# Moving the first layernorm's row scaling for the routed rows from GpSimd to ScalarE, with a precomputed per-row shift and re-planned semaphore counts

A Trainium2 kernel in raw Bass, reviewed for correctness before it was run.

## The reference

~~~python
import numpy as np
import jax
import jax.numpy as jnp
def _softmax(x, axis=-1):
    return jax.nn.softmax(x, axis=axis)
def _gelu(x):
    return jax.nn.gelu(x, approximate=True)
def _silu(x):
    return jax.nn.silu(x)
def _sigmoid(x):
    return jax.nn.sigmoid(x)
def _layernorm(x, axis=-1, eps=1e-05):
    m = jnp.mean(x, axis=axis, keepdims=True)
    v = jnp.var(x, axis=axis, keepdims=True)
    return (x - m) / jnp.sqrt(v + eps)
def _scatter_add(tgt, idx, src, axis=0):
    return tgt.at[idx].add(src)
def _segment_sum(src, seg, n):
    return jax.ops.segment_sum(src, seg, n)
kernel_name = 'mk_seq_postln_d1_jaxref_r8_889007'
def setup_inputs(seed: int=0):
    np.random.seed(seed)
    _w = jnp.asarray
    def _L0_attn_setup():
        import jax, jax.numpy as jnp
        import numpy as np
        D_MODEL = 128
        N_HEADS = 16
        LAMBDA = 0.5
        EPS = 1e-09
        key = jax.random.key(seed)
        ks = jax.random.split(key, 5)
        B, L, D = (2, 256, D_MODEL)
        scale = 1.0 / np.sqrt(D)
        return {'x': jax.random.normal(ks[0], (B, L, D), dtype=jnp.float32), 'Wq': jax.random.normal(ks[1], (D, D), dtype=jnp.float32) * scale, 'bq': jnp.zeros((D,), dtype=jnp.float32), 'Wk': jax.random.normal(ks[2], (D, D), dtype=jnp.float32) * scale, 'bk': jnp.zeros((D,), dtype=jnp.float32), 'Wv': jax.random.normal(ks[3], (D, D), dtype=jnp.float32) * scale, 'bv': jnp.zeros((D,), dtype=jnp.float32), 'Wo': jax.random.normal(ks[4], (D, D), dtype=jnp.float32) * scale, 'bo': jnp.zeros((D,), dtype=jnp.float32)}
    _L0_attn_in = _L0_attn_setup()
    def _L0_ffn_setup():
        import jax, jax.numpy as jnp
        import numpy as np
        JITTER_EPS = 0.01
        def phi_routing(logits, jitter_eps=JITTER_EPS):
            m, sel = jax.lax.top_k(logits, 2)
            T, E = logits.shape
            m1 = m[:, :1]
            factor1 = jnp.maximum(jnp.abs(logits), m1)
            mask1 = (m1 - logits) / factor1 > 2.0 * jitter_eps
            p1 = jax.nn.softmax(jnp.where(mask1, -jnp.inf, logits), axis=-1)
            mult1 = jnp.take_along_axis(p1, sel[:, :1], axis=-1)
            m2 = m[:, 1:2]
            factor2 = jnp.maximum(jnp.abs(logits), m2)
            mask2 = (m2 - logits) / factor2 > 2.0 * jitter_eps
            drop_top1 = jnp.arange(E)[None, :] == sel[:, :1]
            p2 = jax.nn.softmax(jnp.where(mask2 | drop_top1, -jnp.inf, logits), axis=-1)
            mult2 = jnp.take_along_axis(p2, sel[:, 1:2], axis=-1)
            return (jnp.concatenate([mult1, mult2], axis=-1), sel)
        key = jax.random.key(seed)
        k = jax.random.split(key, 5)
        B, S, H, F, E = (1, 64, 128, 512, 8)
        return {'hidden_states': jax.random.normal(k[0], (B, S, H), jnp.float32), 'gate_w': jax.random.normal(k[1], (E, H), jnp.float32) * 0.02, 'w1': jax.random.normal(k[2], (E, F, H), jnp.float32) * 0.02, 'w2': jax.random.normal(k[3], (E, H, F), jnp.float32) * 0.02, 'w3': jax.random.normal(k[4], (E, F, H), jnp.float32) * 0.02}
    _L0_ffn_in = _L0_ffn_setup()
    _d = {'L0_attn_x': _L0_attn_in['x'], 'L0_attn_Wq': _L0_attn_in['Wq'], 'L0_attn_bq': _L0_attn_in['bq'], 'L0_attn_Wk': _L0_attn_in['Wk'], 'L0_attn_bk': _L0_attn_in['bk'], 'L0_attn_Wv': _L0_attn_in['Wv'], 'L0_attn_bv': _L0_attn_in['bv'], 'L0_attn_Wo': _L0_attn_in['Wo'], 'L0_attn_bo': _L0_attn_in['bo'], 'L0_ffn_gate_w': _L0_ffn_in['gate_w'], 'L0_ffn_w1': _L0_ffn_in['w1'], 'L0_ffn_w2': _L0_ffn_in['w2'], 'L0_ffn_w3': _L0_ffn_in['w3']}
    _x0 = _d['L0_attn_x']
    _d['L0_attn_x'] = jax.random.normal(jax.random.fold_in(jax.random.key(seed), 1), (16, 512, 128), dtype=_x0.dtype)
    del _x0
    return _d
def reference(L0_attn_x, L0_attn_Wq, L0_attn_bq, L0_attn_Wk, L0_attn_bk, L0_attn_Wv, L0_attn_bv, L0_attn_Wo, L0_attn_bo, L0_ffn_gate_w, L0_ffn_w1, L0_ffn_w2, L0_ffn_w3):
    def _L0_attn_ref(x, Wq, bq, Wk, bk, Wv, bv, Wo, bo):
        import jax, jax.numpy as jnp
        import numpy as np
        D_MODEL = 128
        N_HEADS = 16
        LAMBDA = 0.5
        EPS = 1e-09
        B, L, D = x.shape
        H = N_HEADS
        dk = D // H
        def heads(y):
            return y.reshape(B, L, H, dk).transpose(0, 2, 1, 3)
        Q = heads(x @ Wq.T + bq)
        K = heads(x @ Wk.T + bk)
        V = heads(x @ Wv.T + bv)
        scores = jnp.einsum('bhqd,bhkd->bhqk', Q, K) / jnp.sqrt(jnp.float32(dk))
        probs = jax.nn.softmax(scores, axis=-1)
        intervened = probs.at[:, :, :, 0].set(0.0)
        denom = jnp.clip(intervened.sum(axis=-1, keepdims=True), 1e-09, None)
        intervened = intervened / denom
        combined = probs + LAMBDA * (intervened - probs)
        attn_out = jnp.einsum('bhqk,bhkd->bhqd', combined, V)
        attn_out = attn_out.transpose(0, 2, 1, 3).reshape(B, L, D)
        return attn_out @ Wo.T + bo
    def _L0_ffn_ref(hidden_states, gate_w, w1, w2, w3):
        import jax, jax.numpy as jnp
        import numpy as np
        JITTER_EPS = 0.01
        def phi_routing(logits, jitter_eps=JITTER_EPS):
            m, sel = jax.lax.top_k(logits, 2)
            T, E = logits.shape
            m1 = m[:, :1]
            factor1 = jnp.maximum(jnp.abs(logits), m1)
            mask1 = (m1 - logits) / factor1 > 2.0 * jitter_eps
            p1 = jax.nn.softmax(jnp.where(mask1, -jnp.inf, logits), axis=-1)
            mult1 = jnp.take_along_axis(p1, sel[:, :1], axis=-1)
            m2 = m[:, 1:2]
            factor2 = jnp.maximum(jnp.abs(logits), m2)
            mask2 = (m2 - logits) / factor2 > 2.0 * jitter_eps
            drop_top1 = jnp.arange(E)[None, :] == sel[:, :1]
            p2 = jax.nn.softmax(jnp.where(mask2 | drop_top1, -jnp.inf, logits), axis=-1)
            mult2 = jnp.take_along_axis(p2, sel[:, 1:2], axis=-1)
            return (jnp.concatenate([mult1, mult2], axis=-1), sel)
        B, S, H = hidden_states.shape
        E = w1.shape[0]
        x = hidden_states.reshape(-1, H)
        logits = x @ gate_w.T
        routing_weights, selected = phi_routing(logits)
        T = x.shape[0]
        wte = jnp.zeros((T, E), x.dtype).at[jnp.arange(T)[:, None], selected].add(routing_weights)
        out = jnp.zeros_like(x)
        for e in range(E):
            h = jax.nn.silu(x @ w1[e].T) * (x @ w3[e].T)
            out = out + wte[:, e:e + 1] * (h @ w2[e].T)
        return out.reshape(B, S, H)
    x = L0_attn_x
    x = _layernorm(x + _L0_attn_ref(x, L0_attn_Wq, L0_attn_bq, L0_attn_Wk, L0_attn_bk, L0_attn_Wv, L0_attn_bv, L0_attn_Wo, L0_attn_bo), axis=-1)
    x = _layernorm(x + _L0_ffn_ref(x, L0_ffn_gate_w, L0_ffn_w1, L0_ffn_w2, L0_ffn_w3), axis=-1)
    return x
_drawn_inputs = setup_inputs
def setup_inputs(seed=0):
    import zlib
    import numpy as np
    out = dict(_drawn_inputs(seed))
    spreads = {'L0_attn_bq': (0.0, 0.756),
     'L0_attn_bk': (0.0, 0.8),
     'L0_attn_bv': (0.0, 0.1),
     'L0_attn_bo': (0.0, 0.1)}
    factors = {'L0_ffn_gate_w': 3.968, 'L0_ffn_w1': 3.481, 'L0_ffn_w2': 3.463, 'L0_ffn_w3': 3.464}
    for name, (base, spread) in spreads.items():
        noise = np.random.default_rng([zlib.crc32(name.encode()), seed]).standard_normal(out[name].shape)
        drawn = base * np.exp(spread * noise) if base else spread * noise
        out[name] = jnp.asarray(drawn.astype(out[name].dtype))
    for name, factor in factors.items():
        out[name] = (out[name] * factor).astype(out[name].dtype)
    return out
~~~

## The kernel before

This version passed the check below.

Parts that the change does not touch are left out, as marked.

~~~python
from contextlib import ExitStack
import numpy as np
import concourse.bass as bass
from concourse import mybir
P = 128
NB, L, D = 16, 512, 128
NH = 16
DK = D // NH
NT = NB * L
QC = L // P
HG = 4
NG = NH // HG
VW = 32
PARTS = 3
KR = PARTS * PARTS * DK
KPLANES = 2 * PARTS
MB = 3
MR = 2
E, F = 8, 512
FC = F // P
HALVES = 2
TK = HALVES * P
REGION = NT + TK
FULL = 2 * NT // TK - (E - 1)
TILES = FULL + (2 * NT - FULL * TK) // P + E - 1
ROUTED = NB - 3
FIRST = 2 * ROUTED * L // TK - (E - 1)
ROW = 132
SKIP = 1 << 20
IDLE = 24
EPS = 1e-5
JITTER2 = 0.02
SCALE = float(1.0 / np.sqrt(np.float32(DK)))
BIG = 3.0e38
def layer(nc, xT, x, wqT, wkT, wvT, woT, bq, bk, bv, bo, gateT, w1T, w3T, w2T, out):
    f32, bf16, i32 = mybir.dt.float32, mybir.dt.bfloat16, mybir.dt.int32
    ALU, ACT, AXX = mybir.AluOpType, mybir.ActivationFunctionType, mybir.AxisListType.X
    q_parts_d = nc.dram_tensor("q_parts_d", [2, PARTS, DK, NH * L], bf16).ap()
    k_parts_d = nc.dram_tensor("k_parts_d", [2, KPLANES, DK, NH * L], bf16).ap()
    y_d = nc.dram_tensor("y_d", [2 * NT, D], f32).ap()
    rows_d = nc.dram_tensor("rows_d", [E * REGION + E * TK, ROW], f32).ap()
# ... lines 42 to 45 left out
    with ctx:
        def sb(name, shape, dt=f32):
            return ctx.enter_context(nc.sbuf_tensor(name + "_sb", shape, dt))
        def sem(name):
            return ctx.enter_context(nc.semaphore(name))
        regions = [sb(f"region{n}", [P, E * F]) for n in range(4)]
        QS = [regions[n][:, :].bitcast(bf16).rearrange("p (h q) -> p h q", h=NH) for n in (0, 1)]
        KS = [regions[n][:, :].bitcast(bf16).rearrange("p (h q) -> p h q", h=NH) for n in (2, 3)]
        W1, W3, W2 = regions[0], regions[2], regions[1]
        pt_flat = [sb(f"probs{n}", [P, HG * QC * L]) for n in range(2)]
        PT = [t[:, :].rearrange("p (j c q) -> p j c q", j=HG, c=QC) for t in pt_flat]
# ... lines 57 to 71 left out
        QM, KM = ([t[:, n, :] for n in range(MB)] for t in maxima_sb)
        full = [sb(f"full_{n}", [P, L]) for n in "qk"]
        qk_parts = [sb(f"{n}_parts", [P, PARTS, L], bf16) for n in "qk"]
        VE = [sb(f"values{n}", [P, QC, NH, VW]) for n in range(2)]
        notkey0 = sb("notkey0", [P, 1])
        warm = sb("warm", [P, 1])
        rowmax = [sb(f"rowmax{n}", [P, HG * QC]) for n in range(2)]
        negmax = [sb(f"negmax{n}", [HG * QC, P]) for n in range(2)]
        negmax_parts = [sb(f"negmax_parts{n}", [HG * QC, MR, P], bf16) for n in range(2)]
        TN = sb("TN", [P, NG, L // VW, VW])
        recips = sb("recips", [P, 3, NG * QC * HG])
        T1, T2 = (sb(n, [P, NG, L // VW, DK]) for n in ("T1", "T2"))
        attn = sb("attn", [P, L // VW, NG, DK])
        attnT = sb("attnT", [D, L])
        attn_out = sb("attn_out", [P, QC, D + E])
        ysum = sb("ysum", [P, QC, D])
        stats = sb("stats", [P, QC, 6])
        meanvar = sb("meanvar", [P, QC, 2])
        minushalf, rstd = (sb(n, [P, QC]) for n in ("minushalf", "rstd"))
        LL = sb("logits", [P, 2, QC, E])
        rev = sb("rev", [P, QC, E])
        eoff = sb("eoff", [P, E])
        top = sb("top", [P, 2, QC])
        mags = sb("magnitudes", [P, QC, E])
        rank = sb("rank", [P, QC])
        H = sb("H", [P, 2, QC, E])
        Hs = sb("Hs", [P, QC, E])
        place = sb("place", [P, QC, E])
        dist = sb("dist", [P, 2, QC, E])
        absl = sb("absl", [P, QC, E])
        factor = sb("factor", [P, 2, QC, E])
        kept = sb("kept", [P, 2, QC, E])
        expd = sb("expd", [P, 2, QC, E])
        wsum = sb("wsum", [P, 2, QC])
# ... lines 106 to 109 left out
        XE = [sb(f"sent{n}", [P, QC, 2, ROW]) for n in range(2)]
        padrow = sb("padrow", [P, ROW])
        f_meanvar = sb("final_meanvar", [P, 2, QC, 2])
        f_vareps, f_negmean, f_rstd, f_shift = (sb(f"final_{n}", [P, 2, QC])
                                                for n in ("vareps", "negmean", "rstd", "shift"))
        f_stats = sb("final_stats", [P, 2, QC, 6])
        partition = sb("partition", [P, 1])
# ... lines 117 to 119 left out
        def table(words):
            first = table_at[0]
            table_at[0] += words
            return table_words[:, first:table_at[0]]
        expert, row0, woff, tile_step = (table(TILES) for n in range(4))
        cnt, tiles, cum, taken, move, upto, start = (table(E) for n in range(7))
# ... lines 126 to 128 left out
        def psum(name, banks):
            return ctx.enter_context(nc.psum_tensor(name, [P, banks, L], f32))
# ... lines 131 to 135 left out
        RING, YRING = 6, 3
        values_flat = VE[0][:, :, :, :].rearrange("p c h v -> p (c h v)")
        XG = [values_flat[:, n * HALVES * ROW:(n + 1) * HALVES * ROW].rearrange("p (w r) -> p w r", w=HALVES)
              for n in range(RING)]
        parts_flat = [t[:, :, :].rearrange("p t q -> p (t q)").bitcast(f32) for t in qk_parts]
        XGT = [parts_flat[1][:, n * TK:(n + 1) * TK] for n in range(2)]
        XB = [QM[0].bitcast(f32), QM[1].bitcast(f32),
              values_flat[:, RING * HALVES * ROW:RING * HALVES * ROW + TK], parts_flat[1][:, 2 * TK:3 * TK]]
        BRING = len(XB)
        at = 0
        SG = [carve(0, at + n * FC * TK, FC * TK).rearrange("p (c q) -> p c q", c=FC) for n in range(2)]
        at += 2 * FC * TK
        HH = [carve(0, at + n * FC * TK, FC * TK).rearrange("p (c q) -> p c q", c=FC) for n in range(2)]
        at += 2 * FC * TK
        YO = [carve(0, at + n * TK, TK).rearrange("p (w d) -> p w d", w=HALVES) for n in range(YRING)]
        W1T, W3T = ([t[:, :] for t in ts] for ts in (xT_sb, full))
        up_ps, lin_ps = (mx_ps[:, 2 * n:2 * n + 2, :].rearrange("p k (c q) -> p (k c) q", q=TK) for n in range(2))
        xgt_ps, y_ps = ring_ps[0][:, 0, :], ring_ps[1][:, 0, :]
        def tile_by_expert(first, last):
            words = (last - first) * E
            return [parts_flat[0][0:1, n * words:(n + 1) * words].rearrange("p (t e) -> p t e", e=E) for n in range(2)]
        FRING, RRING = 6, 4
# ... lines 158 to 160 left out
        RES = [carve3(2 * FRING + n) for n in range(RRING)]
# ... lines 162 to 201 left out
        UNITS, STEPS = NB * NG, 2 * QC
        PERIODS = range(-3 * NG, NB * NG)
        def is_unit(u):
            return 0 <= u < UNITS
        def is_seq(b):
            return 0 <= b < NB
        BEHIND = {(0, 3): ("k1", 2), (1, 3): ("v0", 1), (1, 5): ("v1", 1), (1, 7): ("px", -2),
                  (2, 5): ("wo0", -1), (2, 7): ("wo1", -1), (3, 3): ("q0", 3), (3, 5): ("q1", 3), (3, 7): ("k0", 3)}
        ONCE = {(-2 * NG, 4): ("gc", 0), (-2 * NG + 1, 0): ("gw", 0)}
        ROUTE = {(0, 0): range(0, 3), (0, 2): range(3, 6), (0, 4): range(6, 9), (1, 0): range(9, 10), (1, 4): range(10, 13),
# ... lines 212 to 230 left out
        TAIL_RING = {(1, 1): ("px", NB - 2), (5, 0): ("wo0", NB - 1), (5, 1): ("wo1", NB - 1),
                     (15, 1): ("px", NB - 1)}
        TAIL = ring_count
# ... lines 234 to 278 left out
        SPARE, SENT = 16, 16 * 2 * QC
        NORM, LN, RT, SENT_STEPS, OFFS = 8, 2 * QC, 20, QC + 3, QC + 1
        block = ctx.enter_context(nc.Block())
        @block.sync
        def _(sp):
# ... lines 284 to 382 left out
            load_x(NB - 1)
            sp.wait_ge(s_scattered, SPARE + SENT * ROUTED)
            sp.wait_ge(s_tab_done, 1)
            sp.wait_ge(s_pv_ready, UNITS - NG)
# ... lines 387 to 405 left out
            for t in range(TILES):
# ... lines 407 to 410 left out
                elif t == FIRST:
                    sp.wait_ge(s_scattered, SPARE + SENT * NB)
                    sp.wait_ge(s_pad, 16 * E)
                    sp.wait_ge(s_tab_done, 3)
# ... lines 415 to 440 left out
        def _(pe):
            def ring_bank(*what):
                n = ring_at[what]
                if n >= 3:
                    pe.wait_ge(s_ring_done, n - 2 if n < TAIL else n)
                return bank_of(n)
            def maxima(u, c):
# ... lines 448 to 619 left out
        def _(act):
            for dst, src in ((bq_sb, bq), (bk_sb, bk)):
                nc.scalar.dma_start(dst[:, :], src).then_inc(s_biases_qk, 16)
            act.wait_ge(s_pool_const, 1)
            nc.scalar.activation(warm[:, :], ones[:, 0:1], ACT.Identity).then_inc(s_warm, 1)
            act.wait_ge(s_biases_qk, 16 * 2)
            def ring_bank(*what):
                act.wait_ge(s_ring_ready, ring_at[what] + 1)
                return bank_of(ring_at[what])
            def exp_chunk(u, i):
                if i == 0 and u >= 2:
                    act.wait_ge(s_pv_ready, u - 1)
                nc.scalar.activation(PT[u % 2][:, i // QC, i % QC, :], ring_bank("st", u, i),
                                     ACT.Exp, scale=SCALE).then_inc(s_ring_done, 1)
            def negmax_rows(u):
                if u >= 2:
                    act.wait_ge(s_m_split, u - 1)
                nc.scalar.activation(negmax[u % 2][:, :], ring_bank("mT", u)[0:HG * QC, 0:P], ACT.Copy)\
                  .then_inc(s_ring_done, 1)
            def behind(name, b):
                if name == "gc":
                    act.wait_ge(s_weights, s_weights_last)
                    nc.scalar.activation(wog_sb[:, 0:D], wo_sb[:, :], ACT.Copy, scale=0.5).then_inc(s_woh, 1)
                bank = ring_bank(name, b)
                if name in ("q0", "q1", "k0", "k1"):
                    which = int(name[0] == "k")
                    if b > 0:
                        act.wait_ge(*split_done(b - 1, which))
                    done = nc.scalar.activation(full[which][:, half(name)], bank[:, 0:L // 2], ACT.Identity,
                                                bias=(bq_sb, bk_sb)[which][:, 0:1])
                elif name == "gc":
                    nc.scalar.activation(wvg_sb[:, D:D + E], bank[:, 0:E], ACT.Copy)
                    done = nc.scalar.activation(ysum[:, 0:2, :], bank[:, P:3 * P].rearrange("p (n d) -> p n d", n=2), ACT.Copy)
                elif name == "gw":
                    nc.scalar.activation(wog_sb[:, D:D + E], bank[:, 0:E], ACT.Copy)
                    done = nc.scalar.activation(bog_sb[:, :], bank[:, E:2 * E], ACT.Copy)
                elif name in ("v0", "v1"):
                    chunks = slice(QC // 2 * int(name[1:]), QC // 2 * (int(name[1:]) + 1))
                    if b == 0:
                        act.wait_ge(s_const_dve, 10)
                    if b >= 2:
                        act.wait_ge(s_pv_ready, NG * (b - 1))
                    if b >= 3:
                        act.wait_ge(s_pre, 2 * (b - 2))
                    rows = bank[:, 0:QC // 2 * (D + E)].rearrange("p (c d) -> p c d", c=QC // 2)
                    nc.scalar.activation(xgate[b % 3][:, chunks, :], rows[:, :, D:D + E], ACT.Copy)
                    done = nc.scalar.activation(VE[b % 2][:, chunks, :, DK:2 * DK],
                                                rows[:, :, 0:D].rearrange("p c (h d) -> p c h d", h=NH), ACT.Copy)
                elif name in ("wo0", "wo1"):
                    chunks = slice(QC // 2 * int(name[2:]), QC // 2 * (int(name[2:]) + 1))
                    if b > 0:
                        act.wait_ge(s_ysum, b)
                        act.wait_ge(s_pre, 2 * b)
                    done = nc.scalar.activation(attn_out[:, chunks, :], bank[:, 0:QC // 2 * (D + E)]
                                                .rearrange("p (c d) -> p c d", c=QC // 2), ACT.Copy)
# ... lines 675 to 678 left out
            def load_first_queries(u):
                act.wait_ge(*stored(0, 0))
                act.wait_ge(s_ones, 1)
                if u < MB:
                    for j in range(HG):
                        nc.scalar.dma_start(maxima_rows(QM, u, j), maxima_queries(u, j)).then_inc(maxima_in(u)[0], 16)
                nc.scalar.dma_start(score_rows(QS[0], u), score_queries(0, u)).then_inc(qk_loaded(u)[0], 16)
            def magnitudes(b):
                act.wait_ge(s_logits, b + 1)
                if b > 0:
                    act.wait_ge(s_rt, RT * b)
                nc.scalar.activation(mags[:, :, :], LL[:, 0, :, :], ACT.Abs).then_inc(s_mags, 1)
            def routing_exp(b):
                act.wait_ge(s_rt, RT * b + 8)
                nc.scalar.activation(expd[:, :, :, :], dist[:, :, :, :], ACT.Exp, scale=-1.0).then_inc(s_expd, 1)
            for p in PERIODS:
                b, g = divmod(p, NG)
                for k in range(STEPS):
                    if is_unit(p):
                        exp_chunk(p, 2 * k)
                        exp_chunk(p, 2 * k + 1)
                    if k == 1 and is_unit(p + 1):
                        negmax_rows(p + 1)
                    if (p, k) in ONCE:
                        behind(*ONCE[p, k])
                        if ONCE[p, k] == ("gw", 0):
                            for u in (0, 1):
                                load_first_queries(u)
                    if (g, k) in BEHIND:
                        name, off = BEHIND[g, k]
                        if is_seq(b + off):
                            behind(name, b + off)
                            if (name, b + off) == ("v1", 0):
                                for u in (2, 3):
                                    load_first_queries(u)
                    if (g, k) == (0, 2) and is_seq(b - 2):
                        magnitudes(b - 2)
                    if (g, k) == (0, 6) and is_seq(b - 2):
                        routing_exp(b - 2)
            def copy_weights(t):
                if t >= 2:
                    act.wait_ge(s_lin, t - 1)
                if t == FIRST:
                    act.wait_ge(s_tab_done, 3)
                expert = act.value_load(woff_i[0:1, t:t + 1], min_val=0, max_val=(E - 1) * F)
                for to, held in ((W1T, W1), (W3T, W3)):
                    nc.scalar.activation(to[t % 2], held[:, bass.ds(expert, F)], ACT.Copy, scale=2.0)\
                      .then_inc(s_w_copied, 1)
            def small_tile_in(t):
                act.wait_ge(s_xgt_ready, t - FULL + 1)
                n = P * halves(t)
                nc.scalar.activation(XGT[t % 2][:, 0:n], xgt_ps[:, TK * (t % 2):TK * (t % 2) + n], ACT.Copy)\
                  .then_inc(s_xgt, 1)
            act.wait_ge(s_tab_done, 1)
            act.wait_ge(s_w13, 16 * 2 * NG)
            act.wait_ge(*split_done(NB - 1, 1))
            copy_weights(0)
            for t in range(TILES):
                if is_tile(t + 1):
                    copy_weights(t + 1)
                act.wait_ge(s_up, t + 1)
                if t == 0:
                    act.wait_ge(s_pv_ready, UNITS - 1)
                n = P * halves(t)
                nc.scalar.activation(SG[t % 2][:, :, 0:n], up_ps[:, :, 0:n], ACT.Silu).then_inc(s_silu, 1)
                if FULL <= t + 1 < TILES:
                    small_tile_in(t + 1)
                if t in (0, 10):
                    magnitudes(NB - 2 if t == 0 else NB - 1)
                if t in (1, 13):
                    routing_exp(NB - 2 if t == 1 else NB - 1)
                for place in range(2):
                    if (t, place) in TAIL_RING:
                        behind(*TAIL_RING[t, place])
            for b in range(NB):
                act.wait_ge(s_f_rstd, 3 * (b + 1))
                if b >= RRING:
                    act.wait_ge(s_f_stored[b % RRING], 16 * (b // RRING))
                for c in range(QC):
                    last = nc.scalar.activation(RES[b % RRING][:, c, :], sum_ps[b % 4][:, P * c:P * (c + 1)], ACT.Identity,
                                                scale=f_rstd[:, b % 2, c:c + 1], bias=f_shift[:, b % 2, c:c + 1])
                last.then_inc(s_f_norm, 1)
        @block.vector
        def _(dve):
            V = nc.vector
# ... lines 764 to 770 left out
            def clear(n):
# ... lines 772 to 774 left out
                cst(V.tensor_scalar(VE[n][:, 0, :, 2 * DK + 1], VE[n][:, 0, :, 2 * DK + 1], notkey0[:, 0:1],
                                    None, ALU.mult))
                cst(V.memset(XE[n][:, :, :, :], 0.0))
            dve.wait_ge(s_const, 1)
            clear(0)
# ... lines 780 to 782 left out
            dve.wait_ge(s_k0_step, 1)
            V.tensor_tensor(exact[:, :], exact[:, :], parts[:, 0, :], ALU.subtract).then_inc(s_k0_step, 1)
            dve.wait_ge(s_k0_step, 2)
            V.tensor_copy(parts[:, 1, :], exact[:, :]).then_inc(s_k0_step, 1)
            dve.wait_ge(s_k0_step, 3)
            V.tensor_tensor(parts[:, 2, :], exact[:, :], parts[:, 1, :], ALU.subtract).then_inc(s_k0_split, 1)
            V.memset(regions[3][64:P, :], two_ones).then_inc(s_ones, 1)
            clear(1)
            def maxima(u, c):
                n = QC * u + c
                if c == 0 and u >= 2:
                    dve.wait_ge(s_ring_ready, ring_at["mT", u - 2] + 1)
                dve.wait_ge(s_mx_ready, n + 1)
                V.tensor_reduce(rowmax[u % 2][:, :].rearrange("p (j c) -> p j c", c=QC)[:, :, c], mx_ps[:, :, :], axis=AXX,
                                op=ALU.max, negate=True).then_inc(s_mx_done, 1)
            def sums_by_query(u):
                b, g = divmod(u, NG)
                if g == 0 and b > 0:
                    dve.wait_ge(s_norm, NORM * (b - 1) + 7)
                dve.wait_ge(s_pv_ready, u + 1)
                V.transpose(TN[:, g, :, :].rearrange("p c v -> p (c v)"), acc_ps[:, 0, :]).then_inc(s_acc_drained, 1)
            SUMS = TN[:, :, :, :].rearrange("p g c v -> p (g c) v")
            def second_sums(b):
                dve.wait_ge(s_acc_drained, NG * (b + 1))
                dve.wait_ge(s_norm, NORM * b)
                V.scalar_tensor_tensor(out=recips[:, 1, :], in0=SUMS[:, :, 2 * DK], scalar=1e-9, in1=SUMS[:, :, 2 * DK + 1],
                                       op0=ALU.mult, op1=ALU.max).then_inc(s_norm, 1)
            def reciprocals(b):
                dve.wait_ge(s_norm, NORM * b + 2)
                V.reciprocal(recips[:, 0, :], recips[:, 0, :]).then_inc(s_norm, 1)
            def attn_to_rows(b):
                dve.wait_ge(s_norm, NORM * (b + 1))
                if b > 0:
                    dve.wait_ge(s_ring_ready, ring_at["wo1", b - 1] + 1)
                V.transpose(attnT[:, :], attn[:, :, :, :].rearrange("p c g d -> p (c g d)")).then_inc(s_at, 1)
            def ln_stats(b, chunks):
                dve.wait_ge(s_ysum, b + 1)
                for c in chunks:
                    V.bn_stats(stats[:, c, :], ysum[:, c, :]).then_inc(s_ln, 1)
            def ln_moments(b, chunks):
                if b > 0:
                    dve.wait_ge(s_sent_step, SENT_STEPS * (b - 1) + QC)
                for c in chunks:
                    dve.wait_ge(s_ln, LN * b + c + QC)
                    V.bn_aggr(meanvar[:, c, :], stats[:, c, :]).then_inc(s_ln, 1)
            H1, H2 = H[:, 0, :, :], H[:, 1, :, :]
            L1, L2 = LL[:, 0, :, :], LL[:, 1, :, :]
            def per_chunk(x):
                return x.unsqueeze(2).to_broadcast([P, QC, E])
            def per_choice(x):
                return x.unsqueeze(1).to_broadcast([P, 2, QC, E])
            def route(rb, step):
                par = rb % 2
                def rt(n):
                    dve.wait_ge(s_rt, RT * rb + n)
                if step in (0, 6):
                    if step == 0:
# ... lines 840 to 843 left out
                elif step in (1, 7):
                    rt(step)
                    s = step // 6
                    done = V.scalar_tensor_tensor(out=dist[:, s, :, :], in0=LL[:, s, :, :], scalar=-1.0,
                                                  in1=per_chunk(top[:, s, :]), op0=ALU.mult, op1=ALU.add)
                elif step in (2, 8):
                    rt(step)
                    done = V.scalar_tensor_tensor(out=absl[:, :, :], in0=dist[:, step // 6, :, :], scalar=0.0,
                                                  in1=rev[:, :, :], op0=ALU.is_equal, op1=ALU.mult)
                elif step in (3, 9):
                    rt(step)
                    done = V.tensor_reduce(rank[:, :], absl[:, :, :], axis=AXX, op=ALU.max)
                elif step in (4, 10):
                    rt(step)
                    done = V.tensor_tensor(H1 if step == 4 else H2, absl[:, :, :], per_chunk(rank[:, :]), ALU.is_equal)
                elif step == 5:
                    rt(step)
                    done = V.scalar_tensor_tensor(out=L2, in0=H1, scalar=-BIG, in1=L1, op0=ALU.mult, op1=ALU.add)
                elif step == 11:
                    rt(step)
# ... lines 864 to 868 left out
                elif step == 13:
                    rt(step)
                    done = V.scalar_tensor_tensor(out=kept[:, :, :, :], in0=factor[:, :, :, :], scalar=JITTER2,
                                                  in1=dist[:, :, :, :], op0=ALU.mult, op1=ALU.is_ge)
                elif step == 14:
                    rt(step)
                    dve.wait_ge(s_expd, rb + 1)
                    done = V.tensor_tensor(factor[:, :, :, :], kept[:, :, :, :], expd[:, :, :, :], ALU.mult)
                elif step == 15:
                    rt(step)
                    done = V.tensor_reduce(wsum[:, :, :], factor[:, :, :, :], axis=AXX, op=ALU.add)
                elif step == 16:
                    rt(step)
                    if is_seq(rb - 2):
                        dve.wait_ge(s_scattered, SPARE + SENT * (rb - 1))
                    done = V.reciprocal(XE[par][:, :, :, D + 1].rearrange("p c s -> p s c"), wsum[:, :, :])
                elif step == 17:
                    dve.wait_ge(s_offs, OFFS * (rb + 1))
                    done = V.tensor_tensor(place[:, :, :], prefix[:, 0, :, :], offs[:, 0:QC, :], ALU.add)
                elif step == 18:
                    rt(step)
                    done = V.tensor_tensor(factor[:, :, :, :], H[:, :, :, :], per_choice(place[:, :, :]), ALU.mult)
                elif step == 19:
                    rt(step)
# ... lines 893 to 899 left out
            def whole_tiles(n, rows):
                tb(V.tensor_copy(tabi[:, :], n))
                tb(V.tensor_scalar(tabi[:, :], tabi[:, :], rows.bit_length() - 1, None, ALU.logical_shift_right))
                tb(V.tensor_copy(tiles, tabi[:, :]))
            def running_sum():
# ... lines 905 to 909 left out
                tb(V.tensor_tensor(cum, of[:, E:2 * E], of[:, E - 4:2 * E - 4], ALU.add))
            def tile_places(first, last):
                ge, gn = tile_by_expert(first, last)
                which = slice(first, last)
# ... lines 914 to 923 left out
                tb(V.tensor_reduce(no, gn, axis=AXX, op=ALU.add))
            def tile_rows(first, last, rows):
                which = slice(first, last)
                no = tile_step[:, 0:last - first]
# ... lines 928 to 1081 left out
        def _(pool):
            G = nc.gpsimd
# ... lines 1084 to 1100 left out
            cst(G.iota(partition[:, :], pattern=[[0, 1]], base=0, channel_multiplier=1,
                       allow_small_or_imprecise_dtypes=True))
            cst(G.tensor_scalar(notkey0[:, :], partition[:, :], 0.0, None, ALU.is_gt))
            cst(G.iota(dest[:, :, :], pattern=[[NT, 2], [P, QC]], base=0, channel_multiplier=1,
                       allow_small_or_imprecise_dtypes=True))
# ... lines 1106 to 1110 left out
            def split_negmax(u):
# ... lines 1112 to 1116 left out
                G.tensor_tensor(negmax_parts[u % 2][:, 1, :], negmax[u % 2][:, :], negmax_parts[u % 2][:, 0, :],
                                ALU.subtract).then_inc(s_m_split, 1)
            def split_qk(b, which):
                n = split_no(b, which)
# ... lines 1121 to 1125 left out
                pool.wait_ge(s_split_step, 3 * n + 1)
                G.tensor_tensor(exact[:, :], exact[:, :], parts[:, 0, :], ALU.subtract).then_inc(s_split_step, 1)
                pool.wait_ge(s_split_step, 3 * n + 2)
                G.tensor_copy(parts[:, 1, :], exact[:, :]).then_inc(s_split_step, 1)
                pool.wait_ge(s_split_step, 3 * n + 3)
                G.tensor_tensor(parts[:, 2, :], exact[:, :], parts[:, 1, :], ALU.subtract).then_inc(s_split, 1)
            def values_without_key0(b):
                VEb = VE[b % 2]
# ... lines 1134 to 1139 left out
                pool.wait_ge(s_v_step, 3 * b + 1)
                G.tensor_scalar(VEb[:, 0, :, DK:2 * DK], VEb[:, 0, :, 0:DK], notkey0[:, 0:1], None,
                                ALU.mult).then_inc(s_v_step, 1)
                G.tensor_copy(VEb[:, 1:QC, :, DK:2 * DK], VEb[:, 1:QC, :, 0:DK]).then_inc(s_v_step, 1)
            SUMS = TN[:, :, :, :].rearrange("p g c v -> p (g c) v")
            z = SUMS[:, :, 2 * DK]
            product, second, inverse2 = (recips[:, n, :] for n in range(3))
            def product_of_sums(b):
                pool.wait_ge(s_norm, NORM * b + 1)
                G.tensor_tensor(product, second, z, ALU.mult).then_inc(s_norm, 1)
            def normalise(b):
                def by_head(t):
# ... lines 1152 to 1154 left out
                pool.wait_ge(s_norm, NORM * b + 3)
                G.tensor_tensor(inverse2, product, z, ALU.mult).then_inc(s_norm, 1)
                pool.wait_ge(s_norm, NORM * b + 4)
                G.tensor_tensor(product, product, second, ALU.mult).then_inc(s_norm, 1)
                G.tensor_tensor(by_head(T2), SUMS[:, :, DK:2 * DK], per_head(2), ALU.mult).then_inc(s_norm, 1)
                pool.wait_ge(s_norm, NORM * b + 6)
                G.tensor_tensor(by_head(T1), SUMS[:, :, 0:DK], per_head(0), ALU.mult).then_inc(s_norm, 1)
                pool.wait_ge(s_norm, NORM * b + 7)
                if b > 0:
# ... lines 1164 to 1169 left out
                    pool.wait_ge(s_weights, s_weights_last)
                G.tensor_tensor(x_sb[:, :, :], x_sb[:, :, :],
                                bo_sb[:, :].unsqueeze(1).to_broadcast([P, QC, D]), ALU.add).then_inc(s_xb, 1)
            def residual(b):
                pool.wait_ge(s_ring_done, ring_at["wo1", b] + 1)
                if b > 0:
                    pool.wait_ge(s_logits, b)
                G.tensor_tensor(pregate[:, :, :], attn_out[:, :, D:D + E], xgate[b % 3][:, :, :], ALU.add)\
                 .then_inc(s_pre, 1)
                pool.wait_ge(s_xb, b + 1)
                if b > 0:
                    pool.wait_ge(s_sent_step, SENT_STEPS * b)
                G.tensor_tensor(ysum[:, :, :], attn_out[:, :, 0:D], x_sb[:, :, :], ALU.add).then_inc(s_ysum, 1)
            def inverse_deviation(b):
                pool.wait_ge(s_ln, LN * (b + 1))
                G.tensor_scalar(rstd[:, :], meanvar[:, :, 1], EPS, 4.0, ALU.add, ALU.mult).then_inc(s_rstd, 1)
                pool.wait_ge(s_rstd, 2 * b + 1)
                pool.wait_ge(s_pre, 2 * b + 1)
                G.tensor_tensor(pregate[:, :, :], pregate[:, :, :],
                                bog_sb[:, :].unsqueeze(1).to_broadcast([P, QC, E]), ALU.add).then_inc(s_pre, 1)
                G.tensor_tensor(rstd[:, :], rstd[:, :], minushalf[:, :], ALU.pow).then_inc(s_rstd, 1)
                pool.wait_ge(s_rstd, 2 * b + 2)
                pool.wait_ge(s_pre, 2 * b + 2)
                if b > 0:
                    pool.wait_ge(s_rt, RT * b)
                    pool.wait_ge(s_mags, b)
                G.tensor_tensor(LL[:, 0, :, :], pregate[:, :, :],
                                rstd[:, :].unsqueeze(2).to_broadcast([P, QC, E]), ALU.mult).then_inc(s_logits, 1)
            def send_x(b):
                pool.wait_ge(s_rstd, 2 * (b + 1))
                if b >= 2:
                    pool.wait_ge(s_scattered, SPARE + SENT * (b - 1))
                first, second = XE[b % 2][:, :, 0, 0:D], XE[b % 2][:, :, 1, 0:D]
                for c in range(QC):
                    G.tensor_scalar(first[:, c, :], ysum[:, c, :], meanvar[:, c, 0:1], rstd[:, c:c + 1],
                                    ALU.subtract, ALU.mult).then_inc(s_sent_step, 1)
                pool.wait_ge(s_sent_step, SENT_STEPS * b + QC)
                G.tensor_copy(second, first).then_inc(s_sent_step, 1)
                G.tensor_copy(XE[b % 2][:, :, :, D].bitcast(i32).rearrange("p c s -> p s c"), dest[:, :, :])\
                 .then_inc(s_sent_step, 1)
                pool.wait_ge(s_sent_step, SENT_STEPS * b + QC + 2)
                G.tensor_scalar(dest[:, :, :], dest[:, :, :], float(L), None, ALU.add).then_inc(s_sent_step, 1)
            def count_rows(b):
                pool.wait_ge(s_ring_done, ring_at["px", b] + 1)
                if b > 0:
                    pool.wait_ge(s_rt, RT * (b - 1) + 18)
                if b == ROUTED + 1:
                    pool.wait_ge(s_tab_done, 1)
                if b > 0:
                    pool.wait_ge(s_offs, OFFS * b)
                G.tensor_copy(offs[:, 0, :], offs[:, QC, :] if b > 0 else eoff[:, :]).then_inc(s_offs, 1)
                for c in range(QC):
                    pool.wait_ge(s_offs, OFFS * b + 1 + c)
                    G.tensor_tensor(offs[:, c + 1, :], offs[:, c, :], prefix[:, 1, c, :], ALU.add).then_inc(s_offs, 1)
            def scatter(b, s, chunks=range(QC)):
                pool.wait_ge(s_rt, RT * (b + 1))
                pool.wait_ge(s_sent_step, SENT_STEPS * (b + 1))
                for c in chunks:
                    G.indirect_dma_start(rows_d, bass.IndirectOffsetOnAxis(ap=pos[b % 2][:, s, c:c + 1], axis=0),
                                         XE[b % 2][:, c, s, :], None).then_inc(s_scattered, 16)
            r = E * REGION
            G.dma_start(rows_d[r:r + E * TK, :].rearrange("(e p) w -> p e w", p=P),
                        padrow[:, :].unsqueeze(1).to_broadcast([P, E * HALVES, ROW])).then_inc(s_scattered, 16)
            for p in PERIODS:
                b, g = divmod(p, NG)
                if is_unit(p + 1):
                    split_negmax(p + 1)
                if g == 1 and is_seq(b - 1):
                    product_of_sums(b - 1)
                if g == 3 and is_seq(b - 1):
                    inverse_deviation(b - 1)
                if g == 0:
                    if is_seq(b - 3):
                        scatter(b - 3, 0)
                    if is_seq(b - 2):
                        pool.wait_ge(s_rt, RT * (b - 2) + 9)
                    if is_seq(b - 1):
                        add_bo(b - 1)
                if g == 1:
                    if is_seq(b - 1):
                        normalise(b - 1)
                    if is_seq(b + 2):
                        split_qk(b + 2, 0)
                if g == 2:
                    if is_seq(b - 2):
                        count_rows(b - 2)
                    if is_seq(b + 2) and b + 2 > 0:
                        split_qk(b + 2, 1)
                    if is_seq(b - 3):
                        scatter(b - 3, 1)
                    if is_seq(b - 1):
                        residual(b - 1)
                    if is_seq(b + 1):
                        values_without_key0(b + 1)
                if g == 3:
                    if is_seq(b - 1):
                        send_x(b - 1)
                    if b == NB - 1:
                        for s in range(2):
                            scatter(b - 2, s)
            def chunk(n):
                return n // QC, range(n % QC, n % QC + 1)
            def tail(t):
                b = NB - 1
                if t == 0:
                    add_bo(b)
                elif t == 1:
                    product_of_sums(b)
                    normalise(b)
                elif t == 2:
                    count_rows(b - 1)
                elif t == 5:
                    residual(b)
                elif t == 7:
                    inverse_deviation(b)
                elif t == 17:
                    send_x(b)
                elif t == 18:
                    count_rows(b)
                elif 20 <= t < 20 + 2 * QC:
                    scatter(b, *chunk(t - 20))
                if 6 <= t < 6 + 2 * QC:
                    scatter(b - 1, *chunk(t - 6))
            for t in range(TILES):
                tail(t)
                pool.wait_ge(s_y, t + 1)
                for w in range(halves(t)):
                    G.indirect_dma_start(y_d, bass.IndirectOffsetOnAxis(
                        ap=XG[t % RING][:, w, D:D + 1].bitcast(i32), axis=0), YO[t % YRING][:, w, :], None,
                        bounds_check=2 * NT - 1, oob_is_err=False).then_inc(s_y_out[t % YRING], 16)
            for b in range(NB):
                n = b % 2
                pool.wait_ge(s_f_step, 2 * QC * (b + 1))
                if b >= 2:
                    pool.wait_ge(s_f_norm, b - 1)
                G.tensor_scalar(f_negmean[:, n, :], f_meanvar[:, n, :, 0], -1.0, None, ALU.mult).then_inc(s_f_rstd, 1)
                pool.wait_ge(s_f_vareps, b + 1)
                G.tensor_tensor(f_rstd[:, n, :], f_vareps[:, n, :], minushalf[:, :], ALU.pow).then_inc(s_f_rstd, 1)
                pool.wait_ge(s_f_rstd, 3 * b + 2)
                G.tensor_tensor(f_shift[:, n, :], f_negmean[:, n, :], f_rstd[:, n, :], ALU.mult).then_inc(s_f_rstd, 1)
_SHAPES = {
    "xT": (D, NT), "x": (NT, D), "wqT": (D, D), "wkT": (D, D), "wvT": (D, D), "woT": (D, D),
# ... lines 1312 to 1314 left out
def kernel(**inputs):
# ... lines 1316 to 1334 left out
    args = [nc.dram_tensor(k, list(_SHAPES[k]), mybir.dt.float32, kind="ExternalInput").ap() for k in _SHAPES]
    out = nc.dram_tensor("out", [NT, D], mybir.dt.float32, kind="ExternalOutput").ap()
# ... lines 1337 to 1340 left out
~~~

## The change

The normalised rows that get scattered to the experts were computed on GpSimd by four `tensor_scalar` calls in `send_x`. The new version has GpSimd compute only `shift = -mean * rstd`. ScalarE then writes each chunk as an `Identity` activation with `scale=rstd` and `bias=shift`, spread over the odd steps of a sequence's first period. GpSimd keeps the duplicate copy and the destination words in `finish_sent`. The aim is to take load off GpSimd while keeping the same rows, counters and scatter order.

~~~diff
--- before.py
+++ after.py
@@ -86,9 +86,9 @@
         attn_out = sb("attn_out", [P, QC, D + E])
         ysum = sb("ysum", [P, QC, D])
         stats = sb("stats", [P, QC, 6])
         meanvar = sb("meanvar", [P, QC, 2])
-        minushalf, rstd = (sb(n, [P, QC]) for n in ("minushalf", "rstd"))
+        minushalf, rstd, shift = (sb(n, [P, QC]) for n in ("minushalf", "rstd", "shift"))
         LL = sb("logits", [P, 2, QC, E])
         rev = sb("rev", [P, QC, E])
         eoff = sb("eoff", [P, E])
         top = sb("top", [P, 2, QC])
@@ -690,8 +690,13 @@
                 nc.scalar.activation(mags[:, :, :], LL[:, 0, :, :], ACT.Abs).then_inc(s_mags, 1)
             def routing_exp(b):
                 act.wait_ge(s_rt, RT * b + 8)
                 nc.scalar.activation(expd[:, :, :, :], dist[:, :, :, :], ACT.Exp, scale=-1.0).then_inc(s_expd, 1)
+            def normed_rows(b, c):
+                if c == 0:
+                    act.wait_ge(s_rstd, 4 * (b + 1))
+                nc.scalar.activation(XE[b % 2][:, c, 0, 0:D], ysum[:, c, :], ACT.Identity, scale=rstd[:, c:c + 1],
+                                     bias=shift[:, c:c + 1]).then_inc(s_sent_step, 1)
             for p in PERIODS:
                 b, g = divmod(p, NG)
                 for k in range(STEPS):
                     if is_unit(p):
@@ -710,8 +715,10 @@
                             behind(name, b + off)
                             if (name, b + off) == ("v1", 0):
                                 for u in (2, 3):
                                     load_first_queries(u)
+                    if g == 0 and k % 2 == 1 and is_seq(b - 2):
+                        normed_rows(b - 2, k // 2)
                     if (g, k) == (0, 2) and is_seq(b - 2):
                         magnitudes(b - 2)
                     if (g, k) == (0, 6) and is_seq(b - 2):
                         routing_exp(b - 2)
@@ -744,8 +751,11 @@
                 if FULL <= t + 1 < TILES:
                     small_tile_in(t + 1)
                 if t in (0, 10):
                     magnitudes(NB - 2 if t == 0 else NB - 1)
+                if t in (2, 16):
+                    for c in range(QC):
+                        normed_rows(NB - 2 if t == 2 else NB - 1, c)
                 if t in (1, 13):
                     routing_exp(NB - 2 if t == 1 else NB - 1)
                 for place in range(2):
                     if (t, place) in TAIL_RING:
@@ -820,9 +830,9 @@
                 for c in chunks:
                     V.bn_stats(stats[:, c, :], ysum[:, c, :]).then_inc(s_ln, 1)
             def ln_moments(b, chunks):
                 if b > 0:
-                    dve.wait_ge(s_sent_step, SENT_STEPS * (b - 1) + QC)
+                    dve.wait_ge(s_rstd, 4 * b)
                 for c in chunks:
                     dve.wait_ge(s_ln, LN * b + c + QC)
                     V.bn_aggr(meanvar[:, c, :], stats[:, c, :]).then_inc(s_ln, 1)
             H1, H2 = H[:, 0, :, :], H[:, 1, :, :]
@@ -1181,29 +1191,30 @@
                     pool.wait_ge(s_sent_step, SENT_STEPS * b)
                 G.tensor_tensor(ysum[:, :, :], attn_out[:, :, 0:D], x_sb[:, :, :], ALU.add).then_inc(s_ysum, 1)
             def inverse_deviation(b):
                 pool.wait_ge(s_ln, LN * (b + 1))
+                if b > 0:
+                    pool.wait_ge(s_sent_step, SENT_STEPS * (b - 1) + QC)
+                if b >= 2:
+                    pool.wait_ge(s_scattered, SPARE + SENT * (b - 1))
                 G.tensor_scalar(rstd[:, :], meanvar[:, :, 1], EPS, 4.0, ALU.add, ALU.mult).then_inc(s_rstd, 1)
-                pool.wait_ge(s_rstd, 2 * b + 1)
+                pool.wait_ge(s_rstd, 4 * b + 1)
                 pool.wait_ge(s_pre, 2 * b + 1)
                 G.tensor_tensor(pregate[:, :, :], pregate[:, :, :],
                                 bog_sb[:, :].unsqueeze(1).to_broadcast([P, QC, E]), ALU.add).then_inc(s_pre, 1)
                 G.tensor_tensor(rstd[:, :], rstd[:, :], minushalf[:, :], ALU.pow).then_inc(s_rstd, 1)
-                pool.wait_ge(s_rstd, 2 * b + 2)
+                pool.wait_ge(s_rstd, 4 * b + 2)
                 pool.wait_ge(s_pre, 2 * b + 2)
                 if b > 0:
                     pool.wait_ge(s_rt, RT * b)
                     pool.wait_ge(s_mags, b)
                 G.tensor_tensor(LL[:, 0, :, :], pregate[:, :, :],
                                 rstd[:, :].unsqueeze(2).to_broadcast([P, QC, E]), ALU.mult).then_inc(s_logits, 1)
-            def send_x(b):
-                pool.wait_ge(s_rstd, 2 * (b + 1))
-                if b >= 2:
-                    pool.wait_ge(s_scattered, SPARE + SENT * (b - 1))
+                G.tensor_tensor(shift[:, :], meanvar[:, :, 0], rstd[:, :], ALU.mult).then_inc(s_rstd, 1)
+                pool.wait_ge(s_rstd, 4 * b + 3)
+                G.tensor_scalar(shift[:, :], shift[:, :], -1.0, None, ALU.mult).then_inc(s_rstd, 1)
+            def finish_sent(b):
                 first, second = XE[b % 2][:, :, 0, 0:D], XE[b % 2][:, :, 1, 0:D]
-                for c in range(QC):
-                    G.tensor_scalar(first[:, c, :], ysum[:, c, :], meanvar[:, c, 0:1], rstd[:, c:c + 1],
-                                    ALU.subtract, ALU.mult).then_inc(s_sent_step, 1)
                 pool.wait_ge(s_sent_step, SENT_STEPS * b + QC)
                 G.tensor_copy(second, first).then_inc(s_sent_step, 1)
                 G.tensor_copy(XE[b % 2][:, :, :, D].bitcast(i32).rearrange("p c s -> p s c"), dest[:, :, :])\
                  .then_inc(s_sent_step, 1)
@@ -1244,8 +1255,10 @@
                     if is_seq(b - 2):
                         pool.wait_ge(s_rt, RT * (b - 2) + 9)
                     if is_seq(b - 1):
                         add_bo(b - 1)
+                    if is_seq(b - 2):
+                        finish_sent(b - 2)
                 if g == 1:
                     if is_seq(b - 1):
                         normalise(b - 1)
                     if is_seq(b + 2):
@@ -1261,10 +1274,8 @@
                         residual(b - 1)
                     if is_seq(b + 1):
                         values_without_key0(b + 1)
                 if g == 3:
-                    if is_seq(b - 1):
-                        send_x(b - 1)
                     if b == NB - 1:
                         for s in range(2):
                             scatter(b - 2, s)
             def chunk(n):
@@ -1277,14 +1288,16 @@
                     product_of_sums(b)
                     normalise(b)
                 elif t == 2:
                     count_rows(b - 1)
+                elif t == 4:
+                    finish_sent(b - 1)
                 elif t == 5:
                     residual(b)
                 elif t == 7:
                     inverse_deviation(b)
                 elif t == 17:
-                    send_x(b)
+                    finish_sent(b)
                 elif t == 18:
                     count_rows(b)
                 elif 20 <= t < 20 + 2 * QC:
                     scatter(b, *chunk(t - 20))
~~~

## The check

The check is the build for the chip, then a run in the instruction-level simulator with its race detector on. The run must end, and the outputs must be finite and agree with the reference within bounds. The ways it can end:

A. it passes
B. a data race: two accesses to the same memory (SBUF, PSUM or DRAM) that nothing orders, a PSUM bank conflict among them
C. a semaphore race: a wait that different increments can meet, or an increment or clear that is not ordered with a wait and can change what the wait sees
D. deadlock or hang: instructions wait on each other for ever, whether the build finds the cycle, the simulator stops, or the run times out
E. NaN or inf turns up in an output or on the way
F. wrong values: finite, but they differ from the reference by more than the check allows
G. a read of memory that was never written or still holds another tile's data, or an access out of bounds
H. the build refuses the kernel: no space, an operand or instruction that the hardware rules do not allow, or a check of the builder such as low-precision accumulation
I. the chip stops the program with an error

## The review, before the run

Notation: (b,g) is a period; sequence s has `inverse_deviation(s)` in (s+1,3), and `normed_rows(s)` and `finish_sent(s)` in (s+2,0).

**`s_rstd` counts.** There are four increments per sequence: variance, pow, product, negation. The waits are `4 * b + 1`, `4 * b + 2` and `4 * b + 3` inside, `4 * (b + 1)` on ScalarE and `4 * b` on VectorE. All agree, and only GpSimd increments. The in-place negation of `shift` waits for its producer, which matters because consecutive GpSimd instructions do not order each other through SBUF.

**`s_sent_step`, now raised by two engines.** `SENT_STEPS` is 7: four from ScalarE, three from GpSimd. The danger is ScalarE's counts for b mixing with GpSimd's last three for b-1. `residual(b)` waits for `SENT_STEPS * b` and precedes `inverse_deviation(b)` in GpSimd order. ScalarE starts b only at `s_rstd >= 4 * (b + 1)`. So all 7b increments land first, and `SENT_STEPS * b + QC` can be met only by the four rows.

**`rstd` and `shift` reuse.** ScalarE reads them for b-1. GpSimd rewrites them after `SENT_STEPS * (b - 1) + QC`. Safe.

**`meanvar`.** Its last reader is now the `shift` product in `inverse_deviation`. VectorE's `dve.wait_ge(s_rstd, 4 * b)` covers both reads for b-1.

**`ysum`.** ScalarE reads it later than GpSimd did. `residual(b)` still waits for 7b, which includes the rows of b-1.

**`XE`.** ScalarE's write for b must follow the scatters of b-2. GpSimd waits for `SPARE + SENT * (b - 1)` before the first `s_rstd` increment, so the order carries to ScalarE. Both halves of scatter b-2 are issued in (b+1,0) and (b+1,2), before that wait in (b+1,3). VectorE writes column 129, GpSimd column 128 and columns 0 to 127 of slot 1, ScalarE columns 0 to 127 of slot 0; these are disjoint. The initial `memset` is ordered through VectorE, `s_ln` and `s_rstd`.

**Deadlock in the main loop.** ScalarE at (b,0), k=1 waits for `inverse_deviation(b-2)`. It already waited for that function's `s_logits` at k=2. The new `shift` operations wait only on GpSimd itself.
In return, `finish_sent(b-2)` holds GpSimd until ScalarE's k=7 in (b,0). GpSimd's next call, `split_negmax` in (b,1), already depends on ScalarE's `negmax_rows` at k=1 of that later period. No new cycle arises.

**Tail.** The main loop sends sequences 0 to 13.
- Sequence 14: rows at ScalarE t=2, finish at GpSimd t=4, `residual(15)` at 5, scatter from 6.
- Sequence 15: deviation at t=7, rows at 16, finish at 17, scatter from 20 to 27.
- The gather's wait for all scatters is at `FIRST` = 45.
- GpSimd at t=4 has passed `s_y` 4, which needs silu 3, issued after ScalarE's t=2 block. Neither side waits on the other's future.

**Least trusted place.** `inverse_deviation(15)` at t=7 waits for `SPARE + SENT * 14` when chunk 0 of scatter 14 was issued at t=6. One doubt is whether those 16 counts could stand in for part of scatter 13. The old `send_x(15)` had the same wait at t=17 with all eight chunks of scatter 14 issued, and that passed. The new placement is less exposed. In the main loop each sequence's scatters are drained before the next sequence's are issued, as before.

**Numerics.** `ysum*rstd - mean*rstd` is the old expression expanded. Per the Trainium skill's "ScalarE: Activation LUTs", the affine step is one fp32 multiply-add and Identity is cheap filler in every table set. Routing logits do not use this path, so choices cannot flip.

**Build.** `shift` adds 16 bytes per partition; SBUF is well filled, so a small risk remains. Operand shapes match the existing final normalisation. Hidden waits on `s_rstd` with the old count of two would be a race; none is visible.

Chances: A 87%, B 4%, C 3%, D 2%, E 0.5%, F 1%, G 0.5%, H 1.5%, I 0.5%.
Forecast: A

## The result

The version passed the check. It also gave the right result on a Trainium2 chip.

## An earlier try

An earlier version of this change failed with a semaphore race:

~~~text
SemaphoreRace: Pool (I-22448) increments semaphore 153:scattered from 144 to 160 and is not ordered after Activation (I-15108)'s wait for it >= 144, which can be met by Pool (I-22069) (incremented it to 16), Pool (I-22324) (incremented it to 32), Pool (I-22327) (incremented it to 48), Pool (I-22330) (incremented it to 64), Pool (I-22333) (incremented it to 80), Pool (I-22398) (incremented it to 96), Pool (I-22401) (incremented it to 112), Pool (I-22404) (incremented it to 128), Pool (I-22407) (incremented it to 144) and also by Pool (I-22324) (incremented it to 32), Pool (I-22327) (incremented it to 48), Pool (I-22330) (incremented it to 64), Pool (I-22333) (incremented it to 80), Pool (I-22398) (incremented it to 96), Pool (I-22401) (incremented it to 112), Pool (I-22404) (incremented it to 128), Pool (I-22407) (incremented it to 144) and this update: on hardware the wait may pass after either.
~~~

From that version to this one:

~~~diff
--- before.py
+++ after.py
@@ -688,20 +688,18 @@
                 if b > 0:
                     act.wait_ge(s_rt, RT * b)
                 nc.scalar.activation(mags[:, :, :], LL[:, 0, :, :], ACT.Abs).then_inc(s_mags, 1)
             def routing_exp(b):
                 act.wait_ge(s_rt, RT * b + 8)
                 nc.scalar.activation(expd[:, :, :, :], dist[:, :, :, :], ACT.Exp, scale=-1.0).then_inc(s_expd, 1)
             def normed_rows(b, c):
                 if c == 0:
                     act.wait_ge(s_rstd, 4 * (b + 1))
-                    if b >= 2:
-                        act.wait_ge(s_scattered, SPARE + SENT * (b - 1))
                 nc.scalar.activation(XE[b % 2][:, c, 0, 0:D], ysum[:, c, :], ACT.Identity, scale=rstd[:, c:c + 1],
                                      bias=shift[:, c:c + 1]).then_inc(s_sent_step, 1)
             for p in PERIODS:
                 b, g = divmod(p, NG)
                 for k in range(STEPS):
                     if is_unit(p):
                         exp_chunk(p, 2 * k)
                         exp_chunk(p, 2 * k + 1)
                     if k == 1 and is_unit(p + 1):
@@ -1190,18 +1188,20 @@
                  .then_inc(s_pre, 1)
                 pool.wait_ge(s_xb, b + 1)
                 if b > 0:
                     pool.wait_ge(s_sent_step, SENT_STEPS * b)
                 G.tensor_tensor(ysum[:, :, :], attn_out[:, :, 0:D], x_sb[:, :, :], ALU.add).then_inc(s_ysum, 1)
             def inverse_deviation(b):
                 pool.wait_ge(s_ln, LN * (b + 1))
                 if b > 0:
                     pool.wait_ge(s_sent_step, SENT_STEPS * (b - 1) + QC)
+                if b >= 2:
+                    pool.wait_ge(s_scattered, SPARE + SENT * (b - 1))
                 G.tensor_scalar(rstd[:, :], meanvar[:, :, 1], EPS, 4.0, ALU.add, ALU.mult).then_inc(s_rstd, 1)
                 pool.wait_ge(s_rstd, 4 * b + 1)
                 pool.wait_ge(s_pre, 2 * b + 1)
                 G.tensor_tensor(pregate[:, :, :], pregate[:, :, :],
                                 bog_sb[:, :].unsqueeze(1).to_broadcast([P, QC, E]), ALU.add).then_inc(s_pre, 1)
                 G.tensor_tensor(rstd[:, :], rstd[:, :], minushalf[:, :], ALU.pow).then_inc(s_rstd, 1)
                 pool.wait_ge(s_rstd, 4 * b + 2)
                 pool.wait_ge(s_pre, 2 * b + 2)
                 if b > 0:
~~~

## Which parts matter

Each of these was run through the same check:

- the change without its part at lines 824 to 1186 (from `dve.wait_ge(s_sent_step, SENT_STEPS * (b - 1) + QC)`) of the kernel before: failed with a data race ("RaceCondition: Single-core race (core 0) / READ(rstd_sb) without proper synchronization with prior op WRITE(rstd_sb) which is Pool instruction #128, but this READ is only synchronized with Pool instructions through #126. / Prior Instruction I-22287 :  PL TensorScalarPtr wait:S[ln_step]>=16 out=[dt.float32@rstd_sb_set:[[4, 128], [1, 4]]] in=[dt.float32@meanvar_sb_set+1:[[8, 128], [2, 4]], 0.00001, 4] op0=AluOpType.add reverse0=False op1=AluOpType.mult reverse1=False apply_transpose=False is_tensor_scalar_addr=False is_scalar_tensor_tensor=False is_tensor_")

## Why

The riskiest edge is the reuse of an `XE` slot. ScalarE writes rows for sequence b into `XE[b % 2]`, the buffer the scatters of b-2 read. `SENT` is 16 * 2 * 4 = 128 and `SPARE` is 16, so `SPARE + SENT * (b - 1)` counts the pad rows plus all scatters of sequences 0 to b-2.

The earlier try put this wait on ScalarE, in `normed_rows`, and failed with a semaphore race. The wait for 144 is that expression at b = 2, reached by ScalarE in period (4,0). GpSimd issues the first half of sequence 1's scatters in (4,0), with nothing ordering that after ScalarE's wait. The tool's second way to reach 144 leaves out the first increment (I-22069) and includes the one from 144 to 160. So the wait could pass with one earlier DMA still unfinished.

The passing version puts the same wait in `inverse_deviation`, on GpSimd, which issues the scatters. For b = 2 it stands in (3,3). Sequence 0's scatters were issued in (3,0) and (3,2), and sequence 1's come in (4,0), after the wait in GpSimd's own order. ScalarE inherits the order through `act.wait_ge(s_rstd, 4 * (b + 1))`, since all four increments of b come after that wait.

The second risk is the count of `s_rstd`, now four per sequence. The run without the part at lines 824 to 1186 failed with a data race on `rstd`. That part covers three edits together: VectorE's wait, the two added GpSimd waits, and the first `4 * b + 1`. With the old `2 * b + 1`, trip b = 1 waits for 3, which trip 0's four increments have already met. The prior write in the message waits for `ln_step` >= 16, which is LN * (b + 1) = 8 * 2, so it is trip 1's variance write. The `pow` that follows reads `rstd` in place behind that stale wait, which fits. The printed message does not show the reading instruction, and the three edits were not run apart, so the match is an inference.

The reuse of `rstd` and `shift` is closed by `pool.wait_ge(s_sent_step, SENT_STEPS * (b - 1) + QC)`, which waits for ScalarE's four rows of b-1. `meanvar` is closed by `dve.wait_ge(s_rstd, 4 * b)`: the fourth increment follows the product that reads the mean, and the first follows the read of the variance. `ysum` is closed by `residual`'s wait for `SENT_STEPS * b`.

`s_sent_step` now has two incrementing engines, but their turns do not mix. `residual(b)` waits for 7b before `inverse_deviation(b)` releases ScalarE, and GpSimd's last three increments wait for ScalarE's four.

No cycle forms in the tail. ScalarE writes sequence 14's rows at t = 2 and GpSimd finishes them at t = 4. At t = 7 `inverse_deviation(15)` needs `s_sent_step` 7 * 14 + 4 = 102, which the t = 2 rows supply. ScalarE's t = 16 rows need that t = 7 work, and GpSimd's t = 17 finish needs those rows.

One point stays open. At t = 7 the wait is 16 + 128 * 14 = 1808, after `scatter(14)` chunk 0 was issued at t = 6. The detector accepted it, and accepted the old kernel's same count at t = 17. Nothing shown says why.

## On a chip

This version also gave the right result on a Trainium2 chip. The Trainium skill's "DMA: Bandwidth & Descriptors" says that nothing orders DMAs across the 16 DMA engines and that a later DMA's increments can fill a shared count, so one right run does not prove that the tail's wait for 1808 always means sequence 13 has landed.

## The review in hindsight

The forecast was right. The deciding step was the `XE` paragraph: "GpSimd waits for `SPARE + SENT * (b - 1)` before the first `s_rstd` increment, so the order carries to ScalarE", with the placing of the scatters in (b+1,0) and (b+1,2). The earlier try differs from the passing version only in where that wait stands, and it failed. The review also checked the four-per-sequence count wait by wait, and the run without the new first wait and the other edits of its part shows that this area mattered.

One real gap in the review's argument concerns the tail. The review feared that a chunk of scatter 14 could stand in for part of scatter 13, and closed the doubt by comparison: the old wait "passed" and "The new placement is less exposed". That supports the forecast for this check. It does not show that the count is unambiguous on hardware, and the review named no line that orders the two.

## What to carry to other kernels

When work moves to another engine, keep a wait on a shared DMA count on the engine that issues those DMAs, ahead of its next issue, and pass the result on through a semaphore with an unambiguous count. The same threshold on the consuming engine can be met by a later DMA. When a producer gains increments per trip, recompute every wait on that semaphore, since an old multiple can already be met by an earlier trip. One right run on a chip, of a count with later DMAs already in flight, is not by itself proof of order.
